# A change to a kernel

A Trainium2 kernel in raw Bass. Each change is traced through the code before it is run; then its result is given, and at the end why.

## The inputs

From the reference program:

~~~python
kernel_name = 'mk_recurrent_d2_jaxref_r8_e3ce61'
~~~

The reference program's inputs, by name, type and shape:

~~~text
L0_attn_x: float32 [16, 256, 128]
L0_attn_phazor: float32 [128, 2]
L0_attn_phazor_init: float32 [128, 2]
L0_attn_last_conv_re: float32 [128]
L0_attn_last_conv_im: float32 [128]
L0_ffn_router_w: float32 [128, 32]
L0_ffn_w_gate: float32 [32, 128, 96]
L0_ffn_w_up: float32 [32, 128, 96]
L0_ffn_w_down: float32 [32, 96, 128]
L0_ffn_sh_gate: float32 [128, 256]
L0_ffn_sh_up: float32 [128, 256]
L0_ffn_sh_down: float32 [256, 128]
L0_ffn_sh_gate_w: float32 [128, 1]
L1_attn_wq: float32 [128, 128]
L1_attn_bq: float32 [128]
L1_attn_wk: float32 [128, 128]
L1_attn_bk: float32 [128]
L1_attn_wv: float32 [128, 128]
L1_attn_bv: float32 [128]
L1_ffn_w_gate: float32 [8, 128]
L1_ffn_w_fc: float32 [8, 64, 128]
L1_ffn_w_proj: float32 [8, 128, 64]
~~~

## The kernel

This version passes the check below. Parts that the changes do not touch are left out, as marked.

~~~python
from contextlib import ExitStack
import concourse.bass as bass
from concourse import mybir
ALU = mybir.AluOpType
ACT = mybir.ActivationFunctionType
AX = mybir.AxisListType
F32 = mybir.dt.float32
BF16 = mybir.dt.bfloat16
I32 = mybir.dt.int32
U32 = mybir.dt.uint32
P = 128
SEQ = 256
NSEQ = 16
NT = NSEQ * SEQ // P
GT = 4
NG = NT // GT
GW = GT * P
E0, I0, TOP0 = 32, 96, 4
ISH = 256
E1, I1 = 8, 64
CH1 = E1 * I1 // P
NH = 2
HT = NT // NH
ST = -(-(HT * P * TOP0 + E0 * (P - 1)) // P // GT) * GT
SG = ST // GT
FSEQ = NSEQ // 2
VW = P + 1
NORM_AT = {-1: 3, 3: 4, 5: 5, 8: 6, 10: 7}
BATCHES = ((0, 2), (2, 2), (4, 1), (5, 1), (6, 1), (7, 1))
BT = 8
PRE, EARLY = 5, 2
EPS = 1e-5
FIRST = 2
SCALE = float(P) ** -0.5
class Chain:
    def __init__(self, eng, sem):
        self.eng, self.sem, self.n, self.base = eng, sem, 0, 0
    def mark(self, ins):
        self.n += 1
        ins.then_inc(self.sem, 1)
        return self.base + self.n
    def after(self, mark):
        self.eng.wait_ge(self.sem, mark)
    def link(self, ins):
        self.after(self.mark(ins))
    def link_beside(self, step, count):
        done = [0]
        def link(ins):
            m = self.mark(ins)
            if done[0] < count:
                step(done[0])
                done[0] += 1
            self.after(m)
        return link
def turned(b):
    return NORM_AT.get(b)
def summed(b):
    for ahead in (2, 1):
        if b >= 0 and turned(b + ahead) is not None:
            return 2 * turned(b + ahead) + 2 - ahead
    return None
def gated(b):
    if b == -1:
        return 0
    for k, (first, count) in enumerate(BATCHES[1:], 1):
        if turned(b - 2) == first + count - 1:
            return k
    return None
def batch_of(b):
    for k, (first, count) in enumerate(BATCHES):
        if first <= b // 2 < first + count:
            return k, b - 2 * first
def rsqrt_steps(nc, link, y, v, h):
    w = y.shape[-1]
    yi, vi, half, t = y.bitcast(I32), v.bitcast(I32), h[:, 0:w], h[:, w:2 * w]
    link(nc.vector.tensor_scalar(yi, vi, 1, None, ALU.logical_shift_right))
    nc.vector.tensor_scalar(half, v, -0.5, None, ALU.mult)
    link(nc.vector.tensor_scalar(yi, yi, -1.0, float(0x5F3759DF), ALU.mult, ALU.add))
    for _ in range(3):
        link(nc.vector.tensor_tensor(t, y, y, ALU.mult))
        link(nc.vector.tensor_tensor(t, t, half, ALU.mult))
        link(nc.vector.scalar_tensor_tensor(out=y, in0=t, scalar=1.5, in1=y, op0=ALU.add, op1=ALU.mult))
def build(nc, x, phazor, phazor_init, last_re, last_im, router_w, w_gate, w_up, w_down, sh_gate, sh_up,
          sh_down, sh_gate_w, wq, bq, wk, bk, wv, bv, w_gate1, w_fc, w_proj, out):
    slot_rows = [nc.dram_tensor(f"slot_rows{r}", [ST * P, P], F32, kind="Internal").ap() for r in range(NH)]
    expert_rows = [nc.dram_tensor(f"expert_rows{r}", [ST * P, P], F32, kind="Internal").ap() for r in range(NH)]
    slot_groups = [t.rearrange("(g p j) d -> g p (j d)", p=P, j=GT) for t in slot_rows]
    expert_groups = [t.rearrange("(g p j) d -> g p (j d)", p=P, j=GT) for t in expert_rows]
    x_rows = x.rearrange("b (t p) d -> p (b t) d", p=P)
    out_rows = out.rearrange("b (t p) d -> b p t d", p=P)
    ctx = ExitStack()
    with ctx:
        def sb(name, shape, dt=F32):
            return ctx.enter_context(nc.sbuf_tensor(name, shape, dt))
        def sem(name):
            return ctx.enter_context(nc.semaphore(name))
        x_tok = sb("x_tok", [P, NT, P])
        xn_tok = sb("xn_tok", [P, NT, P])
        xnT = sb("xnT", [P, NT * P])
        sh_tok = sb("sh_tok", [P, NT, P])
        w_gu = sb("w_gu", [P, E0, 2 * I0])
        w_dn = sb("w_dn", [I0, E0 * P])
        logits = sb("logits", [P, NT, E0 + 1])
        top_w = sb("top_w", [P, NT * TOP0])
        slot_of = sb("slot_of", [P, NT * TOP0], I32)
        tile_expert = sb("tile_expert", [1, NH * ST], I32)
        ident = sb("ident", [P, P])
        ones = sb("ones", [P, P])
        rw = sb("rw", [P, E0 + 1])
        shg = sb("shg", [P, ISH])
        shu = sb("shu", [P, ISH])
        shd = sb("shd", [P, ISH // P, P])
        sh_gate_t = sb("sh_gate_t", [P, NT])
        raw1 = sb("raw1", [P, 3, P])
        raw_fc = sb("raw_fc", [P, CH1, P])
        raw_pr = sb("raw_pr", [P, E1, I1])
        raw_g1 = sb("raw_g1", [E1, P])
        w1T = sb("w1T", [P, 2 * P + 2])
        fcT = sb("fcT", [P, CH1, P])
        prT = sb("prT", [P, CH1, P])
        g1T = sb("g1T", [P, E1])
        bqk = sb("bqk", [P, 2])
# ... lines 123 to 153 left out
        cum_em = route_tmp[:, 1, :].rearrange("p (e t) -> p e t", e=E0)
        pos = route_tmp[:, 2, :].rearrange("p (t e) -> p t e", t=HT)
        not_first = route_tmp[:, 3, :].rearrange("p (e t) -> p e t", e=E0)
        cnt_i = sb("cnt_i", [P, E0], I32)
        tiles_e = sb("tiles_e", [P, E0])
        tile_end = sb("tile_end", [P, E0])
        tile_cmp = sb("tile_cmp", [P, E0])
        tile_ex = sb("tile_ex", [P, 1])
        slot_i = sb("slot_i", [P, HT * TOP0], I32)
        slot_a = sb("slot_a", [P, HT * TOP0], I32)
        hs_t = [sb(f"hs_t{u}", [P, 2, SEQ]) for u in range(2)]
        hs_h = [sb(f"hs_h{u}", [P, 2, SEQ]) for u in range(2)]
        rec = sb("rec", [P, 2, SEQ])
        rows_4 = sb("rows_4", [P, 4, GT * P])
        rows = [rows_4[:, u, :] for u in range(4)]
        eo = [zeros[:, u * GT * P:(u + 1) * GT * P] for u in range(4)]
        exT = [raw_fc[:].rearrange("p c d -> p (c d)"), raw_pr[:].rearrange("p e i -> p (e i)")]
        sg = [sb(f"sg{u}", [P, GT, I0]) for u in range(2)]
        act = [sb(f"act{u}", [P, GT, I0]) for u in range(2)]
        actT = [sb(f"actT{u}", [I0, GT * P]) for u in range(2)]
        gath = [buf[:, u * 2 * TOP0 * P:(u + 1) * 2 * TOP0 * P].rearrange("p (n d) -> p n d", d=P)
                for buf in (onehot[:].rearrange("p n e -> p (n e)"), route_tmp[:].rearrange("p a n -> p (a n)"))
                for u in range(2)]
        hg = [rows_4[:, 2 * u:2 * u + 2, :].rearrange("p a (b n) -> p (a b) n", n=SEQ) for u in range(2)]
        s_rec = tab_tmp
        xn1 = rec[:].rearrange("p c (a d) -> p (c a) d", d=P)
        f_sb = trig[:].rearrange("p a t -> p (a t)")[:, 0:2 * SEQ].rearrange("p (a d) -> p a d", d=P)
        f_act = out_cs[:].rearrange("p c (a d) -> p (c a) d", d=P)
        f_w = [sb(f"f_w{u}", [P, 2 * TOP0]) for u in range(2)]
        st1 = sb("st1", [P, 4, 6])
        mv1 = sb("mv1", [P, 4, 2])
        v1 = sb("v1", [P, 4])
        r1 = sb("r1", [P, 4])
        t1 = sb("t1", [P, 8])
        key_of = hs_h[0][:, 0, :]
        v_sb = [w_gu[:].rearrange("p e n -> p (e n)")[:, u * 2 * VW:(u + 1) * 2 * VW].rearrange("p (a d) -> p a d", a=2)
                for u in range(2)]
        lg1 = sb("lg1", [P, NT, E1])
        g8, g8_i = top8[:, 0:BT, :], top8_i[:, 0:BT, :]
        g8_f = sb("g8_f", [P, BT, 2])
        gd = sb("gd", [P, BT])
        gth = sb("gth", [P, BT])
        gw2 = sb("gw2", [P, BT, 2])
        gates = sb("gates", [P, BT, E1])
        gates2 = sb("gates2", [P, BT, E1])
        gate_parts = sb("gate_parts", [P, BT, P // E1, E1], BF16)
        gT = [logits[:].rearrange("p t e -> p (t e)").bitcast(BF16)[:, u * BT * P:(u + 1) * BT * P]
              for u in range(2)]
        nmx = sb("nmx", [P, 2])
        den = sb("den", [P, 2])
        rden = sb("rden", [P, 2])
        pr = hs_h[1]
        pT = hs_t[1]
        mth = sb("mth", [P, SEQ])
        mg = sb("mg", [P, 2, P])
        o_sb = [sb(f"o_sb{u}", [P, 2, P]) for u in range(2)]
        bv_all, bv_rest = mth[0:3, 0:VW], mg[:].rearrange("p a d -> p (a d)")[0:3, 0:VW]
        bv_parts = o_sb[0][0:3, :, :].rearrange("p a d -> p (a d)").bitcast(BF16)[:, 0:3 * VW].rearrange("p (k d) -> p k d", k=3)
        fin = [raw_fc[:, 2 * u:2 * u + 2, :] for u in range(2)]
        ps = ctx.enter_context(nc.psum_tensor("ps", [P, 8, 512], F32))
        def bank(n, width=512):
            return ps[:, n, 0:width]
        x_in = [sem(f"x_in{g}") for g in range(NG)]
        phz_in = sem("phz_in")
        rw_in = sem("rw_in")
        w_in = sem("w_in")
        we_in = sem("we_in")
        zero_set = sem("zero_set")
        filled = [sem(f"filled{r}") for r in range(NH)]
        pool_c = sem("pool_c")
        sel_in = sem("sel_in")
        dve_link = sem("dve_link")
        act_link = sem("act_link")
        pool_link = sem("pool_link")
        wT_ps = sem("wT_ps")
        wT_sb = sem("wT_sb")
        xn_ready = sem("xn_ready")
        xT_ps = sem("xT_ps")
        xT_sb = sem("xT_sb")
        lg_ps = sem("lg_ps")
        lg_sb = sem("lg_sb")
        tw_in = sem("tw_in")
        tw_exp = sem("tw_exp")
        picked_ready = sem("picked_ready")
        rank_ps = sem("rank_ps")
        ex_ready = sem("ex_ready")
        exT_row = sem("exT_row")
        routed = sem("routed")
        slots_ready = sem("slots_ready")
        sent = [sem(f"sent{r}") for r in range(NH)]
        mag_ready = sem("mag_ready")
        tables = sem("tables")
        decay_ready = sem("decay_ready")
        exp_ready = sem("exp_ready")
        sh_ps = sem("sh_ps")
        sh_silu = sem("sh_silu")
        sh_gated = sem("sh_gated")
        sh_hid = sem("sh_hid")
        sh_dn = sem("sh_dn")
        sh_done = sem("sh_done")
        recurred = sem("recurred")
        s_ps = sem("s_ps")
        s_tok = sem("s_tok")
        rows_in = [sem(f"rows_in{u}") for u in range(4)]
        e_xT = sem("e_xT")
        e_xTs = sem("e_xTs")
        e_gu = sem("e_gu")
        e_sg = sem("e_sg")
        e_act = sem("e_act")
        e_aT = sem("e_aT")
        e_aTs = sem("e_aTs")
        e_dn = sem("e_dn")
        e_out = sem("e_out")
        e_stored = [sem(f"e_stored{u}") for u in range(4)]
        g_in = [sem(f"g_in{u}") for u in range(4)]
        c_f = sem("c_f")
        c_fact = sem("c_fact")
        c_xn = sem("c_xn")
        c_xnT = sem("c_xnT")
        c_xn_kept = sem("c_xn_kept")
        c_lg = sem("c_lg")
        c_lgs = sem("c_lgs")
        d_qk = sem("d_qk")
        d_v = sem("d_v")
        d_h = sem("d_h")
        d_qks = sem("d_qks")
        d_vs = sem("d_vs")
        d_hg = sem("d_hg")
        d_gd = sem("d_gd")
        d_gth = sem("d_gth")
        d_gate = sem("d_gate")
        d_gT = sem("d_gT")
        d_gTs = sem("d_gTs")
        d_gb = sem("d_gb")
        d_hs = sem("d_hs")
        d_s = sem("d_s")
        d_nmx = sem("d_nmx")
        biases = sem("biases")
        parts_zero = sem("parts_zero")
        d_p = sem("d_p")
        d_pT = sem("d_pT")
        d_pTs = sem("d_pTs")
        d_o = sem("d_o")
        d_os = sem("d_os")
        d_rden = sem("d_rden")
        d_moe = sem("d_moe")
        d_mth = sem("d_mth")
        d_fin = sem("d_fin")
        stored = [sem(f"stored{u}") for u in range(2)]
        N_W = 12
        N_FILL = 6
        RANKS_AFTER, IDS_AFTER = 2, 4
        N = NH * SG
        def half_starts(n):
            return n % SG == 0
        def half_ends(n):
            return n % SG == SG - 1
        def turned_s(n):
            b = PRE - 1 + n // 2
            return b if n and n % 2 == 0 and b < NSEQ else None
        def norm_step(n):
            since = n - (NH * SG + 1 - 5 * FSEQ // 2)
            return (since // 5, since % 5) if since >= 0 else (0, -1)
        block = ctx.enter_context(nc.Block())
        @block.sync
        def _(sp):
            for t, (a, b, src) in enumerate(((0, 2, phazor), (2, 4, phazor_init),
                                             (4, 5, last_re.rearrange("(d a) -> d a", a=1)),
                                             (5, 6, last_im.rearrange("(d a) -> d a", a=1)))):
                sp.dma_start(phz[:, a:b], src).then_inc(phz_in, 16)
            for g in range(NG):
                sp.dma_start(x_tok[:, g * GT:(g + 1) * GT, :],
                             x_rows[:, g * GT:(g + 1) * GT, :]).then_inc(x_in[g], 16)
            sp.dma_start(rw[:, 0:E0], router_w).then_inc(rw_in, 16)
            sp.dma_start(rw[:, E0:E0 + 1], sh_gate_w).then_inc(rw_in, 16)
            n = 0
            for dst, src in (
                (raw_g1[:], w_gate1),
                (shg[:], sh_gate),
                (shu[:], sh_up),
                (shd[:], sh_down.rearrange("(c p) h -> p c h", p=P)),
                (raw1[:, 0, :], wq),
                (raw1[:, 1, :], wk),
                (raw1[:, 2, :], wv),
                (bqk[:, 0:1], bq.rearrange("(d a) -> d a", a=1)),
                (bqk[:, 1:2], bk.rearrange("(d a) -> d a", a=1)),
                (bv_r[:], bv.rearrange("(a d) -> a d", a=1)),
                (raw_fc[:], w_fc.rearrange("(c e) i h -> (e i) c h", c=CH1)),
                (raw_pr[:], w_proj.rearrange("e h i -> h e i")),
            ):
                sp.dma_start(dst, src).then_inc(w_in, 16)
                n += 1
            assert n == N_W
            sp.wait_ge(pool_c, 7)
            for k in (1, 2):
                sp.dma_start(expert_sel[k * E1:(k + 1) * E1, :, :], expert_sel[0:E1, :, :]).then_inc(sel_in, 16)
            sp.wait_ge(zero_set, 1)
            for r in range(NH):
                flat = slot_rows[r].rearrange("(p c a n) d -> p c a (n d)", p=P, c=N_FILL, n=GT)
                for c in range(N_FILL):
                    sp.dma_start(flat[:, c, :, :], zeros[:, 0:GW].rearrange("p (a n) -> p a n", a=1)
                                 .to_broadcast([P, ST // GT // N_FILL, GW])).then_inc(filled[r], 16)
                if r == 0:
                    sp.dma_start(w_gu[:, :, 0:I0], w_gate.rearrange("e h i -> h e i")).then_inc(we_in, 16)
                    sp.dma_start(w_gu[:, :, I0:2 * I0], w_up.rearrange("e h i -> h e i")).then_inc(we_in, 16)
                    sp.dma_start(w_dn[:].rearrange("i (e h) -> i e h", e=E0),
                                 w_down.rearrange("e i h -> i e h")).then_inc(we_in, 16)
            def store(r, it, slot):
                sp.wait_ge(e_out, r * SG + it + 1)
                sp.dma_start(expert_groups[r][bass.ds(it, 1), :, :].rearrange("a p n -> (a p) n"),
                             eo[slot]).then_inc(e_stored[slot], 16)
            def load(r, it, slot):
                if not (isinstance(it, int) and it < 4 and r == 0):
                    sp.wait_ge(e_xT, r * SG + it - 4 + 1)
                sp.dma_start(rows[slot], slot_groups[r][bass.ds(it, 1), :, :]
                             .rearrange("a p n -> (a p) n")).then_inc(rows_in[slot], 16)
            LAG = 7
            for r in range(NH):
                if r:
                    for it in range(SG - LAG, SG):
                        store(r - 1, it, it % 4)
                sp.wait_ge(sent[r], 16 * HT * TOP0)
                for it in range(8):
                    load(r, it, it % 4)
                    if it >= LAG:
                        store(r, it - LAG, (it - LAG) % 4)
                with sp.Fori(2, SG // 4) as i:
                    for s in range(4):
                        load(r, i * 4 + s, s)
                        store(r, i * 4 + s - LAG, (s - LAG) % 4)
            def store_out(b, u):
                sp.wait_ge(d_fin, b + 1)
                sp.dma_start(out_rows[bass.ds(b, 1), :, :, :].rearrange("a p t d -> (a p) t d"),
                             fin[u]).then_inc(stored[u], 16)
            for it in range(SG - LAG, SG):
                store(NH - 1, it, it % 4)
            with sp.Fori(0, NSEQ // 2 - 1) as i:
                for u in range(2):
                    store_out(i * 2 + u, u)
            for u in range(2):
                store_out(NSEQ - 2 + u, u)
            for s in range(2):
                sp.wait_ge(stored[s], 16 * NSEQ // 2)
        @block.gpsimd
        def _(pool):
            chain = Chain(pool, pool_link)
            g = nc.gpsimd
            chain.link(g.memset(ident[:], 0.0))
            g.affine_select(out=ident[:], in_=ident[:], compare_op=ALU.not_equal, fill=1.0, base=0,
                            pattern=[[-1, P]], channel_multiplier=1).then_inc(pool_c, 1)
            pool.wait_ge(pool_c, 1)
            chain.link(g.memset(not_before[:], 0.0))
            g.affine_select(out=not_before[:], in_=not_before[:], compare_op=ALU.is_gt, fill=-1.0, base=0,
                            pattern=[[1, P]], channel_multiplier=-1).then_inc(pool_c, 1)
            g.iota(iota_e[:], [[1, E0]], base=0, channel_multiplier=0,
                   allow_small_or_imprecise_dtypes=True).then_inc(pool_c, 1)
            g.iota(iota_t1[:], [[1, SEQ]], base=1, channel_multiplier=0,
                   allow_small_or_imprecise_dtypes=True).then_inc(pool_c, 1)
            g.iota(iota_p[:], [[1, 1]], base=0, channel_multiplier=1,
                   allow_small_or_imprecise_dtypes=True).then_inc(pool_c, 1)
            g.tensor_copy(ident_bf[:], ident[:]).then_inc(pool_c, 1)
            chain.link(g.memset(expert_sel[:], 1.0))
            chain.link(g.affine_select(out=expert_sel[:], in_=expert_sel[:], compare_op=ALU.is_ge, fill=0.0,
                                       base=0, pattern=[[P, CH1], [1, P]], channel_multiplier=-I1))
            g.affine_select(out=expert_sel[:], in_=expert_sel[:], compare_op=ALU.is_ge, fill=0.0,
                            base=I1 - 1, pattern=[[-P, CH1], [-1, P]], channel_multiplier=I1).then_inc(pool_c, 1)
            def scaled(dst, table, by):
                return g.tensor_scalar(dst, table, by, None, ALU.mult)
            def cmul(re, im, ar, ai, br, bi, t0, t1):
                scaled(re, ar, br)
                scaled(im, ai, br)
                scaled(t0, ai, bi)
                chain.link(scaled(t1, ar, bi))
                g.tensor_tensor(re, re, t0, ALU.subtract)
                return g.tensor_tensor(im, im, t1, ALU.add)
            pool.wait_ge(phz_in, 64)
            pool.wait_ge(mag_ready, 1)
            g.memset(trig[:, 0, 0:1], 1.0)
            g.memset(trig[:, 1, 0:1], 0.0)
            g.tensor_copy(trig[:, 0, 1:2], cs[:, 1:2])
            chain.link(g.tensor_copy(trig[:, 1, 1:2], cs[:, 2:3]))
            n = 1
            while n < SEQ:
                last = cmul(trig[:, 0, n + 1:2 * n + 1], trig[:, 1, n + 1:2 * n + 1],
                            trig[:, 0, 1:n + 1], trig[:, 1, 1:n + 1], trig[:, 0, n:n + 1], trig[:, 1, n:n + 1],
                            tab_tmp[:, 0:n], tab_tmp[:, n:2 * n])
                n *= 2
                if n < SEQ:
                    chain.link(last)
            last.then_inc(tables, 1)
            g.memset(gate_parts[:], 0.0).then_inc(parts_zero, 1)
            for r in range(NH):
                pool.wait_ge(filled[r], 16 * N_FILL)
                for t in range(HT):
                    if t in (0, FIRST):
                        pool.wait_ge(slots_ready, r * 2 + 1 + t // FIRST)
                    for k in range(TOP0):
                        n = (r * HT + t) * TOP0 + k
                        g.indirect_dma_start(
                            out=slot_rows[r], out_offset=bass.IndirectOffsetOnAxis(ap=slot_of[:, n:n + 1], axis=0),
                            in_=xn_tok[:, r * HT + t, :], in_offset=None).then_inc(sent[r], 16)
            for b in range(NSEQ):
                r = b // (NSEQ // NH)
                if b % (NSEQ // NH) == 0:
                    for u in range(4):
                        pool.wait_ge(e_stored[u], 16 * (r + 1) * SG // 4)
                if b >= 4:
                    pool.wait_ge(c_f, b - 3)
                for j in range(2 * TOP0):
                    n = b * 2 * TOP0 + j
                    g.indirect_dma_start(
                        out=gath[b % 4][:, j, :], out_offset=None, in_=expert_rows[r],
                        in_offset=bass.IndirectOffsetOnAxis(ap=slot_of[:, n:n + 1], axis=0)).then_inc(g_in[b % 4], 16)
        @block.tensor
        def _(pe):
            pe.wait_ge(pool_c, 1)
            pe.wait_ge(rw_in, 32)
            def logits_of(it):
                pe.wait_ge(xT_sb, it + 1)
                if it >= 2:
                    pe.wait_ge(lg_sb, it - 1)
                for j in range(GT):
                    mm = pe.matmul(ps[:, 2 + it % 2, j * (E0 + 1):(j + 1) * (E0 + 1)],
                                   xnT[:, (it * GT + j) * P:(it * GT + j + 1) * P], rw[:], start=True, stop=True)
                mm.then_inc(lg_ps, 1)
            def ranks(r):
                pe.wait_ge(pool_c, 7)
                w = GT * E0
                for g in range(HT // GT):
                    pe.wait_ge(picked_ready, r * HT // GT + g + 1)
                    of = picked[:, g * GT * TOP0:(g + 1) * GT * TOP0, :].rearrange("p (t k) e -> p t k e", k=TOP0)
                    for to, rows_before in ((6, not_before), (7, ones_bf)):
                        for k in range(TOP0):
                            if to == 6:
                                into, chosen = ps[:, 6, g * w:(g + 1) * w], of[:, :, k, :]
                            else:
                                into = bank(7).rearrange("p (e t) -> p e t", t=HT)[:, :, g * GT:(g + 1) * GT]
                                chosen = of[:, :, k, :].rearrange("p t e -> p e t")
                            mm = pe.matmul(into, rows_before[:], chosen, start=(k == 0), stop=(k == TOP0 - 1))
                mm.then_inc(rank_ps, 1)
            def tile_ids(r):
                pe.wait_ge(ex_ready, r + 1)
                pe.transpose(ps[0:1, 7, 0:ST], tile_ex[0:ST, :], ident[0:ST, 0:ST]).then_inc(exT_row, 1)
            def turn_half(r):
                for it in range(r * NG // NH, (r + 1) * NG // NH):
                    pe.wait_ge(xn_ready, it + 1)
                    if it >= 2:
                        pe.wait_ge(xT_sb, it - 1)
                    for j in range(GT):
                        mm = pe.transpose(ps[:, it % 2, j * P:(j + 1) * P], xn_tok[:, it * GT + j, :], ident[:])
                    mm.then_inc(xT_ps, 1)
                    if it % (NG // NH):
                        logits_of(it - 1)
                logits_of((r + 1) * NG // NH - 1)
            turn_half(0)
            ranks(0)
            pe.wait_ge(w_in, 16 * N_W)
            pe.wait_ge(lg_sb, NG // NH)
            pe.matmul(ps[:, 2, 0:P], raw1[:, 0, :], raw1[:, 1, :], start=True, stop=True)
            pe.transpose(ps[:, 2, P:2 * P], raw1[:, 2, :], ident[:])
            pe.matmul(ps[:, 2, 2 * P:2 * P + 1], raw1[:, 0, :], bqk[:, 1:2], start=True, stop=True)
            pe.matmul(ps[:, 2, 2 * P + 1:2 * P + 2], raw1[:, 1, :], bqk[:, 0:1], start=True,
                      stop=True).then_inc(wT_ps, 1)
            for j in range(CH1):
                last = pe.transpose(ps[:, 3, j * P:(j + 1) * P], raw_fc[:, j, :], ident[:])
            last.then_inc(wT_ps, 1)
            for j in range(CH1):
                last = pe.transpose(ps[:, 4, j * P:(j + 1) * P],
                                    raw_pr[:].rearrange("h e i -> h (e i)")[:, j * P:(j + 1) * P], ident[:])
            last.then_inc(wT_ps, 1)
            pe.transpose(ps[:, 5, 0:E1], raw_g1[:], ident[0:E1, 0:E1])
            pe.matmul(ps[0:3, 5, P:2 * P], ones[0:1, 0:3], bv_r[:], start=True, stop=True)
            pe.matmul(ps[0:3, 5, 2 * P:2 * P + 1], bqk[:, 0:1].to_broadcast([P, 3]), bqk[:, 1:2], start=True,
                      stop=True).then_inc(wT_ps, 1)
            tile_ids(0)
            pe.wait_ge(wT_sb, 4)
            def shared_in(it, u, first=False):
                if not first:
                    pe.wait_ge(sh_hid, it - 1)
                xg = xnT[:, bass.ds(it * SEQ, SEQ)]
                for c in range(2):
                    pe.matmul(ps[:, 2 * u, c * SEQ:(c + 1) * SEQ], shg[:, c * P:(c + 1) * P], xg,
                              start=True, stop=True)
                for c in range(2):
                    mm = pe.matmul(ps[:, 2 * u + 1, c * SEQ:(c + 1) * SEQ], shu[:, c * P:(c + 1) * P], xg,
                                   start=True, stop=True)
                mm.then_inc(sh_ps, 1)
            def shared_out(it, u):
                pe.wait_ge(sh_hid, it + 1)
                if not (isinstance(it, int) and it < 2):
                    pe.wait_ge(sh_done, it - 1)
                for j in range(2):
                    for c in range(2):
                        mm = pe.matmul(ps[:, 4 + u, j * P:(j + 1) * P], hs_h[u][:, c, j * P:(j + 1) * P],
                                       shd[:, c, :], start=(c == 0), stop=(c == 1))
                mm.then_inc(sh_dn, 1)
            def turn_s(b):
                pe.wait_ge(recurred, b + 1)
                if not (isinstance(b, int) and b == 0):
                    pe.wait_ge(s_tok, b)
                for j in range(2):
                    mm = pe.transpose(ps[:, 7, j * P:(j + 1) * P], s_rec[:, j * P:(j + 1) * P], ident[:])
                mm.then_inc(s_ps, 1)
            HS = NSEQ // NH
# ... lines 558 to 578 left out
            pe.wait_ge(we_in, 48)
            pe.wait_ge(routed, NH)
            for b in range(EARLY, PRE):
                turn_s(b)
            def ids(at):
                _, v = nc.values_load_multi_w_load_instructions(
                    tile_expert[0:1, bass.ds(at, GT)], engines=[mybir.EngineType.PE], min_val=0, max_val=E0 - 1,
                    skip_runtime_bounds_check_because="VectorE clamps the ids to E0 - 1")
                return v
            def rows_T(n, slot, fills, first=False):
                pe.wait_ge(rows_in[slot], fills * 16)
                if not first:
                    pe.wait_ge(e_xTs, n)
                for j in range(GT):
                    mm = pe.transpose(ps[:, 0, j * P:(j + 1) * P], rows[slot][:, j * P:(j + 1) * P], ident[:])
                mm.then_inc(e_xT, 1)
            def act_T(n, u, first=False):
                pe.wait_ge(e_act, n + 1)
                if not first:
                    pe.wait_ge(e_aTs, n)
                for j in range(GT):
                    mm = pe.transpose(ps[0:I0, 5, j * P:(j + 1) * P], act[u][:, j, :], ident[:])
                mm.then_inc(e_aT, 1)
            def down(n, u, e, first=False):
                pe.wait_ge(e_aTs, n + 1)
                if not first:
                    pe.wait_ge(e_out, n)
                for j in range(GT):
                    mm = pe.matmul(ps[:, 6, j * P:(j + 1) * P], actT[u][:, j * P:(j + 1) * P],
                                   w_dn[:, bass.ds(e[j] * P, P)], start=True, stop=True)
                mm.then_inc(e_dn, 1)
            def gate_up(n, u, e, first=False):
                pe.wait_ge(e_xTs, n + 1)
                if not first:
                    pe.wait_ge(e_act, n - 1)
                for j in range(GT):
                    mm = pe.matmul(ps[:, 1 + 2 * u + j // 2, (j % 2) * 256:(j % 2) * 256 + 2 * I0],
                                   exT[u][:, j * P:(j + 1) * P],
                                   w_gu[:, bass.ds(e[j], 1), :].rearrange("p a n -> p (a n)"),
                                   start=True, stop=True)
                mm.then_inc(e_gu, 1)
            def turn_xn(p):
                pe.wait_ge(c_xn, p + 1)
                for j in range(4):
                    mm = pe.transpose(ps[:, 7, j * P:(j + 1) * P], xn1[:, j, :], ident[:])
                mm.then_inc(c_xnT, 1)
            def gate_logits(p):
                pe.wait_ge(c_xn_kept, p + 1)
                for j in range(4):
                    mm = pe.matmul(ps[:, 7, 2 * SEQ - (4 - j) * E1:2 * SEQ - (3 - j) * E1],
                                   xn_tok[:, p * 4 + j, :], g1T[:], start=True, stop=True)
                return mm
            def turn_between(p):
                if p:
                    pe.wait_ge(c_lgs, p)
                turn_xn(p)
            def logits_between(p):
                gate_logits(p).then_inc(c_lg, 1)
            def start_half(n):
                rows_T(n, n % 4, n // 4 + 1, n == 0)
                rows_T(n + 1, (n + 1) % 4, (n + 1) // 4 + 1)
                gate_up(n, n % 2, ids(n * GT), n == 0)
            def stage_e(n, turn=None):
                e_down = None if half_starts(n) else ids((n - 1) * GT)
                e_next = None if half_ends(n) else ids((n + 1) * GT)
                if e_next is not None:
                    gate_up(n + 1, (n + 1) % 2, e_next, n == 0)
                if e_next is not None and not half_ends(n + 1):
                    rows_T(n + 2, (n + 2) % 4, (n + 2) // 4 + 1)
                act_T(n, n % 2, n == 0)
                if turn is not None:
                    turn()
                if e_down is not None:
                    down(n - 1, (n - 1) % 2, e_down, n == 1)
                if half_ends(n):
                    down(n, n % 2, ids(n * GT))
# ... lines 655 to 668 left out
            def expert_sum(b, u, first):
                pe.wait_ge(d_hs, b + 1)
                if not first:
                    pe.wait_ge(d_fin, b)
                for j in range(2):
                    for c in range(CH1):
                        mm = pe.matmul(ps[:, 3, j * P:(j + 1) * P], hg[u][:, c, j * P:(j + 1) * P], prT[:, c, :],
                                       start=(c == 0), stop=(c == CH1 - 1))
                mm.then_inc(d_moe, 1)
            def turn_gates(k):
                pe.wait_ge(d_gate, k + 1)
                for j in range(4 * BATCHES[k][1]):
                    mm = pe.matmul(ps[:, j // 4, (j % 4) * P:(j % 4 + 1) * P],
                                   gate_parts[:, j, :, :].rearrange("p a e -> p (a e)"), ident_bf[:],
                                   start=True, stop=True)
                mm.then_inc(d_gT, 1)
            pe.wait_ge(sel_in, 32)
            pe.wait_ge(biases, 2)
            def turned_rows(b):
                return xn_tok[:, b * 2:b * 2 + 2, :]
            def project(b):
                pe.wait_ge(c_xn_kept, b // 2 + 1)
                if b:
                    pe.wait_ge(d_nmx, b)
                pe.matmul(ps[:, 6, 0:SEQ], w1T[:, 0:P], turned_rows(b), start=True, stop=True).then_inc(d_qk, 1)
            def values(b):
                if b:
                    pe.wait_ge(d_vs, b)
                for j in range(2):
                    pe.matmul(ps[:, 7, j * VW:(j + 1) * VW], ones_bf[:], bv_rows[:], start=True, stop=False)
                    mm = pe.matmul(ps[:, 7, j * VW:(j + 1) * VW], turned_rows(b)[:, j, :], w1T[:, P:P + VW],
                                   start=False, stop=True)
                mm.then_inc(d_v, 1)
            def scores(b):
                pe.wait_ge(d_qks, b + 1)
                for j in range(2):
                    mm = pe.matmul(ps[:, 6, j * SEQ:(j + 1) * SEQ], key_of[:, j * P:(j + 1) * P], turned_rows(b),
                                   start=True, stop=True)
                mm.then_inc(d_s, 1)
            def hidden_of(b):
                if b:
                    pe.wait_ge(d_hg, b)
                for c in range(CH1):
                    mm = pe.matmul(ps[:, 4 + c // 2, (c % 2) * SEQ:(c % 2 + 1) * SEQ], fcT[:, c, :], turned_rows(b),
                                   start=True, stop=True)
                mm.then_inc(d_h, 1)
            def turn_shares(b):
                pe.wait_ge(d_p, b + 1)
                if b:
                    pe.wait_ge(d_os, b)
                for k in range(2):
                    for j in range(2):
                        mm = pe.transpose(ps[:, 2, k * SEQ + j * P:k * SEQ + (j + 1) * P],
                                          pr[:, j, k * P:(k + 1) * P], ident[:])
                mm.then_inc(d_pT, 1)
            def spread_gates(b, batch, place):
                pe.wait_ge(d_gTs, batch + 1)
                for c in range(CH1):
                    mm = pe.matmul(ps[:, c // 2, (c % 2) * SEQ:(c % 2 + 1) * SEQ], expert_sel[:, c, :],
                                   gT[batch % 2][:, place * SEQ:(place + 1) * SEQ], start=True, stop=True)
                mm.then_inc(d_gb, 1)
            def output(b, u):
                pe.wait_ge(d_pTs, b + 1)
                for j in range(2):
                    for k in range(2):
                        mm = pe.matmul(ps[:, 2, j * P:(j + 1) * P], pT[:, k, j * P:(j + 1) * P],
                                       v_sb[u][:, k, 0:P], start=(k == 0), stop=(k == 1))
                mm.then_inc(d_o, 1)
# ... lines 737 to 765 left out
        def _(sc):
# ... lines 767 to 776 left out
            def copy_logits(it):
                sc.wait_ge(lg_ps, it + 1)
                a.copy(logits[:, it * GT:(it + 1) * GT, :].rearrange("p t e -> p (t e)"),
                       bank(2 + it % 2, GT * (E0 + 1))).then_inc(lg_sb, 1)
            def exp_top(r):
                sc.wait_ge(tw_in, r + 1)
                a.activation(tw[:], tw[:], ACT.Exp).then_inc(tw_exp, 1)
            def copy_half(r):
                for it in range(r * NG // NH, (r + 1) * NG // NH):
                    sc.wait_ge(xT_ps, it + 1)
                    a.copy(xnT[:, it * GW:(it + 1) * GW], bank(it % 2)).then_inc(xT_sb, 1)
                    if it % (NG // NH):
                        copy_logits(it - 1)
                copy_logits((r + 1) * NG // NH - 1)
                sc.wait_ge(lg_sb, (r + 1) * NG // NH)
                a.activation(sh_gate_t[:, r * HT:(r + 1) * HT], logits[:, r * HT:(r + 1) * HT, E0],
                             ACT.Sigmoid).then_inc(sh_gated, 1)
            copy_half(0)
            exp_top(0)
            sc.wait_ge(wT_ps, 4)
            a.copy(w1T[:], bank(2, 2 * P + 2)).then_inc(wT_sb, 1)
            a.copy(fcT[:].rearrange("p a b -> p (a b)"), bank(3)).then_inc(wT_sb, 1)
            a.copy(prT[:].rearrange("p a b -> p (a b)"), bank(4)).then_inc(wT_sb, 1)
            a.copy(g1T[:], bank(5, E1))
            a.copy(bv_all, ps[0:3, 5, P:P + VW]).then_inc(wT_sb, 1)
            def stage_s(it, u):
                sc.wait_ge(sh_ps, it + 1)
                if it >= 2:
                    sc.wait_ge(sh_hid, it - 1)
                a.activation(hs_t[u][:].rearrange("p a t -> p (a t)"), bank(2 * u), ACT.Silu).then_inc(sh_silu, 1)
            def copy_s(b):
                sc.wait_ge(s_ps, b + 1)
                a.copy(xnT[:, bass.ds(b * SEQ, SEQ)], ps[:, 7, 0:SEQ]).then_inc(s_tok, 1)
            for it in range(NSEQ):
                if it == NSEQ // NH:
                    copy_half(1)
                    for b in range(EARLY):
                        copy_s(b)
                stage_s(it, it % 2)
                if it == NSEQ // NH + RANKS_AFTER:
                    exp_top(1)
            for b in range(EARLY, PRE):
                copy_s(b)
            def copy_xT(n, u):
                sc.wait_ge(e_xT, n + 1)
                if not (isinstance(n, int) and n < 2):
                    sc.wait_ge(e_gu, n - 1)
                a.copy(exT[u], bank(0)).then_inc(e_xTs, 1)
            def silu_gate(n, u):
                sc.wait_ge(e_gu, n + 1)
                if not (isinstance(n, int) and n < 2):
                    sc.wait_ge(e_act, n - 1)
                a.activation(sg[u][:].rearrange("p (a b) i -> p a b i", a=2),
                             ps[:, 1 + 2 * u:3 + 2 * u, :].rearrange("p a (b i) -> p a b i", b=2)[:, :, :, 0:I0],
                             ACT.Silu).then_inc(e_sg, 1)
            def copy_out(n, slot, rnd):
                sc.wait_ge(e_dn, n + 1)
                if not (isinstance(rnd, int) and rnd == 0):
                    sc.wait_ge(e_stored[slot], rnd * 16)
                a.copy(eo[slot], bank(6)).then_inc(e_out, 1)
            for r in range(NH):
                sc.wait_ge(filled[r], 16 * N_FILL)
            def copy_aT(n, u):
                sc.wait_ge(e_aT, n + 1)
                if not (isinstance(n, int) and n < 2):
                    sc.wait_ge(e_dn, n - 1)
                a.copy(actT[u][:], ps[0:I0, 5, :]).then_inc(e_aTs, 1)
            def silu_f(p):
                sc.wait_ge(c_f, 2 * p + 2)
                a.activation(f_act, f_sb, ACT.Silu).then_inc(c_fact, 1)
            def copy_xn(p):
                sc.wait_ge(c_xnT, p + 1)
                a.copy(xn_tok[:, bass.ds(p * 4, 4), :].rearrange("p a d -> p (a d)"), bank(7)).then_inc(c_xn_kept, 1)
            def copy_gate_logits(p):
                a.copy(lg1[:, bass.ds(p * 4, 4), :].rearrange("p a e -> p (a e)"),
                       ps[:, 7, 2 * SEQ - 4 * E1:2 * SEQ]).then_inc(c_lgs, 1)
            def logits_between(p, count):
                sc.wait_ge(c_lg, count)
                copy_gate_logits(p)
            def start_half(n):
                copy_xT(n, n % 2)
                copy_xT(n + 1, (n + 1) % 2)
                silu_gate(n, n % 2)
            def stage_e(n, turn=None, after=None):
                if not half_ends(n):
                    silu_gate(n + 1, (n + 1) % 2)
                if not half_ends(n) and not half_ends(n + 1):
                    copy_xT(n + 2, n % 2)
                copy_aT(n, n % 2)
                if turn is not None:
                    turn()
                if not half_starts(n):
                    copy_out(n - 1, (n - 1) % 4, (n - 1) // 4)
                if half_ends(n):
                    copy_out(n, n % 4, n // 4)
                if after is not None:
                    after()
            def tanh_gates(k):
                sc.wait_ge(d_gd, k + 1)
                a.activation(gth[:], gd[:], ACT.Tanh, scale=0.5).then_inc(d_gth, 1)
            for n in range(N):
                q, step = norm_step(n)
                turn = after = None
                if turned_s(n) is not None:
                    turn = lambda: copy_s(turned_s(n))
                if q == 0 and step == 0:
                    sc.wait_ge(sent[0], 16 * HT * TOP0)
                if q and step == 1:
                    turn = lambda: copy_xn(q - 1)
                if q and step == 2:
                    turn = lambda: logits_between(q - 1, q)
                if step == 2:
                    after = lambda: silu_f(q)
                if step == 0 and q == FSEQ // 2 - 1:
                    after = lambda: tanh_gates(0)
                if half_starts(n):
                    start_half(n)
                stage_e(n, turn, after)
            sc.wait_ge(sent[1], 16 * HT * TOP0)
            def tanh_f(p):
                sc.wait_ge(c_f, 2 * p + 2)
                a.activation(f_act, f_sb, ACT.Tanh, scale=0.5).then_inc(c_fact, 1)
            def tanh_moe(b, first):
                sc.wait_ge(d_moe, b + 1)
                if not first:
                    sc.wait_ge(d_fin, b)
                a.activation(mth[:], bank(3, SEQ), ACT.Tanh, scale=0.5).then_inc(d_mth, 1)
            def weigh_output(b, u):
                sc.wait_ge(d_rden, b + 1)
                sc.wait_ge(d_o, b + 1)
                if b >= 2:
                    sc.wait_ge(d_fin, b - 1)
                for j in range(2):
                    last = a.activation(o_sb[u][:, j, :], ps[:, 2, j * P:(j + 1) * P], ACT.Copy,
                                        scale=rden[:, j:j + 1])
                last.then_inc(d_os, 1)
            sc.wait_ge(biases, 2)
            def shift_projected(b):
                sc.wait_ge(d_qk, b + 1)
                if b:
                    sc.wait_ge(d_s, b)
                a.activation(key_of, ps[:, 6, 0:SEQ], ACT.Identity, bias=w1T[:, 2 * P + 1:2 * P + 2],
                             scale=-SCALE).then_inc(d_qks, 1)
            def keep_values(b, u):
                sc.wait_ge(d_v, b + 1)
                if b >= 2:
                    sc.wait_ge(d_o, b - 1)
                a.copy(v_sb[u], ps[:, 7, 0:2 * VW].rearrange("p (a d) -> p a d", a=2)).then_inc(d_vs, 1)
            shift_projected(0)
            keep_values(0, 0)
            for b in range(NSEQ):
                u = b % 2
                sc.wait_ge(d_nmx, b + 1)
                for j in range(2):
                    last = a.activation(pr[:, j, :], pr[:, j, :], ACT.Exp,
                                        bias=nmx[:, j:j + 1], scale=-1.0, accum_out=den[:, j:j + 1])
                last.then_inc(d_p, 1)
                batch, place = batch_of(b)
                if place == 0:
                    sc.wait_ge(d_gT, batch + 1)
                    n = BATCHES[batch][1]
                    a.copy(gT[batch % 2][:, 0:n * 2 * SEQ],
                           ps[:, 0:n, :].rearrange("p a n -> p (a n)")).then_inc(d_gTs, 1)
                if b + 1 < NSEQ:
                    shift_projected(b + 1)
                sc.wait_ge(d_h, b + 1)
                if b >= 2:
                    sc.wait_ge(d_moe, b - 1)
                a.activation(hg[u], ps[:, 4:6, :].rearrange("p a (b n) -> p (a b) n", b=2),
                             ACT.Gelu).then_inc(d_hg, 1)
                if turned(b - 2) is not None:
                    sc.wait_ge(d_v, b + 2)
                    copy_gate_logits(turned(b - 2))
                if b + 1 < NSEQ:
                    keep_values(b + 1, 1 - u)
                sc.wait_ge(d_pT, b + 1)
                a.copy(pT[:].rearrange("p a b -> p (a b)"), bank(2)).then_inc(d_pTs, 1)
                if b:
                    tanh_moe(b - 1, b == 1)
                if b and gated(b - 1) is not None:
                    tanh_gates(gated(b - 1))
                if turned(b + 1) is not None:
                    tanh_f(turned(b + 1))
                if turned(b - 1) is not None:
                    copy_xn(turned(b - 1))
                weigh_output(b, u)
            tanh_moe(NSEQ - 1, False)
        @block.vector
        def _(dve):
            v = nc.vector
            chain = Chain(dve, dve_link)
            link = chain.link
            v.memset(zeros[:, 0:GW], 0.0).then_inc(zero_set, 1)
            v.memset(ones_bf[:], 1.0)
            v.memset(ones[:], 1.0)
            link(v.memset(not_first, 1.0))
            link(v.memset(not_first[:, :, 0:1], 0.0))
            def row_stats(t):
                if t % GT == 0:
                    dve.wait_ge(x_in[t // GT], 16)
                return v.bn_stats(stats[:, t, :], x_tok[:, t, :])
            def norm0(r, beside=None):
                beside = beside or (lambda k: None)
                T0, T1 = r * HT, (r + 1) * HT
                for t in range(T0, T1):
                    last = row_stats(t)
                    if t % 4 == 3:
                        beside((t - T0) // 4)
# ... lines 985 to 995 left out
                for t in range(T0, T1):
                    last = v.tensor_scalar(xn_tok[:, t, :], x_tok[:, t, :], mean[:, t:t + 1], rstd[:, t:t + 1],
                                           ALU.subtract, ALU.mult)
                    if t % GT == GT - 1:
# ... lines 1000 to 1074 left out
            def shared_hidden(it):
                u = it % 2
                dve.wait_ge(sh_silu, it + 1)
                if it >= 2:
                    dve.wait_ge(sh_dn, it - 1)
                v.tensor_tensor(hs_h[u][:].rearrange("p a t -> p (a t)"), hs_t[u][:].rearrange("p a t -> p (a t)"),
                                bank(2 * u + 1), ALU.mult).then_inc(sh_hid, 1)
            def shared_gated(it):
                dve.wait_ge(sh_dn, it + 1)
                v.tensor_tensor(sh_tok[:, it * 2:it * 2 + 2, :],
                                ps[:, 4 + it % 2, 0:SEQ].rearrange("p (a d) -> p a d", a=2),
                                sh_gate_t[:, it * 2:it * 2 + 2].rearrange("p (n a) -> p n a", a=1)
                                .to_broadcast([P, 2, P]), ALU.mult).then_inc(sh_done, 1)
            def shared_step(it):
                shared_hidden(it)
                if it % HS:
                    shared_gated(it - 1)
            def twice(row):
                return row.rearrange("p (a t) -> p a t", a=1).to_broadcast([P, 2, SEQ])
# ... lines 1094 to 1127 left out
            HS = NSEQ // NH
# ... lines 1129 to 1154 left out
            def hidden(n, u):
                dve.wait_ge(e_sg, n + 1)
                if not (isinstance(n, int) and n < 2):
                    dve.wait_ge(e_aT, n - 1)
                v.tensor_tensor(act[u][:].rearrange("p (a b) i -> p a b i", a=2),
                                sg[u][:].rearrange("p (a b) i -> p a b i", a=2),
                                ps[:, 1 + 2 * u:3 + 2 * u, :].rearrange("p a (b i) -> p a b i", b=2)[:, :, :, I0:2 * I0],
                                ALU.mult).then_inc(e_act, 1)
            def sum_step(b, n, marks):
                w, j, k = f_w[b % 2], n % 2, n // 2
                if n == 0:
                    link(v.tensor_copy(w[:], top_w[:, b * 2 * TOP0:(b + 1) * 2 * TOP0]))
                    dve.wait_ge(g_in[b % 4], 16 * 2 * TOP0 * (b // 4 + 1))
                into = f_sb[:, 2 * (b % 2) + j, :]
                if k:
# ... lines 1170 to 1177 left out
            def sum_experts(b):
                marks = []
                for n in range(2 * TOP0):
                    sum_step(b, n, marks)
            def row(b, j):
                return x_tok[:, b * 2 + j, :]
            def mix(p, tanh):
                dve.wait_ge(c_fact, p + 1)
                if tanh:
                    link(v.scalar_tensor_tensor(out=f_sb, in0=f_act, scalar=1.0, in1=f_sb, op0=ALU.add, op1=ALU.mult))
                dve.wait_ge(s_tok, NSEQ)
                link(v.tensor_tensor(f_sb, f_sb if tanh else f_act, xnT[:, p * 2 * SEQ:(p + 1) * 2 * SEQ]
                                     .rearrange("p (a d) -> p a d", d=P), ALU.mult))
                xb = x_tok[:, p * 4:(p + 1) * 4, :]
                link(v.scalar_tensor_tensor(out=xb, in0=f_sb, scalar=0.5 if tanh else 1.0, in1=xb,
                                            op0=ALU.mult, op1=ALU.add))
            def stats1(p):
                for j in range(4):
                    last = v.bn_stats(st1[:, j, :], row(p * 2, j))
                link(last)
                for j in range(4):
                    last = v.bn_aggr(mv1[:, j, :], st1[:, j, :])
                link(last)
            def rstd1(beside=None):
                marks = []
                lk = link if beside is None else chain.link_beside(lambda n: sum_step(beside, n, marks), 2 * TOP0)
                lk(v.tensor_scalar(v1[:], mv1[:, :, 1], EPS, None, ALU.add))
                rsqrt_steps(nc, lk, r1[:], v1[:], t1[:])
            def norm1(p):
                if p:
                    dve.wait_ge(c_xnT, p)
                for j in range(4):
                    last = v.tensor_scalar(xn1[:, j, :], row(p * 2, j), mv1[:, j, 0:1], r1[:, j:j + 1],
                                           ALU.subtract, ALU.mult)
                last.then_inc(c_xn, 1)
            def each(w, nt):
                return w.rearrange("p (t a) -> p t a", a=1).to_broadcast([P, nt, E1])
# ... lines 1215 to 1282 left out
            def least(b, u):
                dve.wait_ge(d_s, b + 1)
                dve.wait_ge(d_vs, b + 1)
                for j in range(2):
                    last = v.tensor_scalar(pr[:, j, :], ps[:, 6, j * SEQ:(j + 1) * SEQ], v_sb[u][:, j, P:VW], None,
                                           ALU.add, ALU.min, accum_out=nmx[:, j:j + 1])
                last.then_inc(d_nmx, 1)
            def gate_hidden(b, u):
                dve.wait_ge(d_gb, b + 1)
                dve.wait_ge(d_hg, b + 1)
                v.tensor_tensor(hg[u], hg[u], ps[:, 0:2, :].rearrange("p a (b n) -> p (a b) n", b=2),
                                ALU.mult).then_inc(d_hs, 1)
# ... lines 1295 to 1321 left out
_INS = ['L0_attn_x', 'L0_attn_phazor', 'L0_attn_phazor_init', 'L0_attn_last_conv_re', 'L0_attn_last_conv_im',
# ... lines 1323 to 1325 left out
_OUTS = [((NSEQ, SEQ, P), 'float32')]
def kernel(**inputs):
# ... lines 1328 to 1333 left out
    for name in _INS:
        a = _np.ascontiguousarray(inputs[name])
        arrays[f"in_{name}_dram"] = a
        args.append(nc.dram_tensor(f"in_{name}_dram", a.shape, _mybir.dt.from_np(a.dtype), kind="ExternalInput").ap())
    for i, (shape, dtype) in enumerate(_OUTS):
        dt = _mybir.dt.from_np(_np.dtype(dtype))
        args.append(nc.dram_tensor(f"out_{i}_dram", shape, dt, kind="ExternalOutput").ap())
# ... lines 1341 to 1345 left out
~~~

## The check

Each version is built for the chip and then run in the instruction-level simulator with its race detector on. The run must end, and the outputs must be finite and agree with the reference within bounds. A version can fail by a data race, a semaphore race, a deadlock, NaN or inf, wrong values, a read of memory that it has not written, or a refusal by the build. The simulator fills memory that was never written with NaN and refuses most reads of bytes that still belong to an earlier tile. The race detector takes semaphore waits and drains, with what follows from them, as order. Queue order serves between TensorE's matmuls and transposes, except in the row-tile case below; on another engine it does not order a compute instruction's write after an earlier compute instruction's read, whatever the distance. It also counts as data races, when nothing orders them, two engines on one PSUM bank and 32-partition quadrant, reads included; two matmuls from different row tiles of one tiling mode into one bank and quadrant; and two Pool instructions in which different Q7 cores both read or both write the same 16 partitions, the cores being counted from each operand's start partition. A wait on an engine's compute instruction covers its earlier compute instructions. Most reads of SBUF or PSUM bytes last written under another tensor's name are refused, padding included.

## Change 1, to the kernel above

~~~diff
--- before.py
+++ after.py
@@ -30,6 +30,7 @@
 BT = 8
 PRE, EARLY = 5, 2
 EPS = 1e-5
+FLIGHT = 2
 FIRST = 2
 SCALE = float(P) ** -0.5
 class Chain:
@@ -240,7 +241,7 @@
         exT_row = sem("exT_row")
         routed = sem("routed")
         slots_ready = sem("slots_ready")
-        sent = [sem(f"sent{r}") for r in range(NH)]
+        sent = [[sem(f"sent{r}_{u}") for u in range(FLIGHT)] for r in range(NH)]
         mag_ready = sem("mag_ready")
         tables = sem("tables")
         decay_ready = sem("decay_ready")
@@ -372,7 +373,8 @@
                 if r:
                     for it in range(SG - LAG, SG):
                         store(r - 1, it, it % 4)
-                sp.wait_ge(sent[r], 16 * HT * TOP0)
+                for u in range(FLIGHT):
+                    sp.wait_ge(sent[r][u], 16 * HT * TOP0 // FLIGHT)
                 for it in range(8):
                     load(r, it, it % 4)
                     if it >= LAG:
@@ -449,9 +451,12 @@
                         pool.wait_ge(slots_ready, r * 2 + 1 + t // FIRST)
                     for k in range(TOP0):
                         n = (r * HT + t) * TOP0 + k
+                        nth, u = (n - r * HT * TOP0) // FLIGHT, n % FLIGHT
+                        if nth:
+                            pool.wait_ge(sent[r][u], 16 * nth)
                         g.indirect_dma_start(
                             out=slot_rows[r], out_offset=bass.IndirectOffsetOnAxis(ap=slot_of[:, n:n + 1], axis=0),
-                            in_=xn_tok[:, r * HT + t, :], in_offset=None).then_inc(sent[r], 16)
+                            in_=xn_tok[:, r * HT + t, :], in_offset=None).then_inc(sent[r][u], 16)
             for b in range(NSEQ):
                 r = b // (NSEQ // NH)
                 if b % (NSEQ // NH) == 0:
@@ -459,6 +464,8 @@
                         pool.wait_ge(e_stored[u], 16 * (r + 1) * SG // 4)
                 if b >= 4:
                     pool.wait_ge(c_f, b - 3)
+                if b:
+                    pool.wait_ge(g_in[(b - 1) % 4], 16 * 2 * TOP0 * ((b - 1) // 4 + 1))
                 for j in range(2 * TOP0):
                     n = b * 2 * TOP0 + j
                     g.indirect_dma_start(
@@ -880,7 +887,8 @@
                 if turned_s(n) is not None:
                     turn = lambda: copy_s(turned_s(n))
                 if q == 0 and step == 0:
-                    sc.wait_ge(sent[0], 16 * HT * TOP0)
+                    for u in range(FLIGHT):
+                        sc.wait_ge(sent[0][u], 16 * HT * TOP0 // FLIGHT)
                 if q and step == 1:
                     turn = lambda: copy_xn(q - 1)
                 if q and step == 2:
@@ -892,7 +900,8 @@
                 if half_starts(n):
                     start_half(n)
                 stage_e(n, turn, after)
-            sc.wait_ge(sent[1], 16 * HT * TOP0)
+            for u in range(FLIGHT):
+                sc.wait_ge(sent[1][u], 16 * HT * TOP0 // FLIGHT)
             def tanh_f(p):
                 sc.wait_ge(c_f, 2 * p + 2)
                 a.activation(f_act, f_sb, ACT.Tanh, scale=0.5).then_inc(c_fact, 1)
~~~

### Trace

1. The hunks in order.
 - Constants: `FLIGHT = 2` is added at module level.
 - Semaphores: `sent` becomes a 2 by 2 list, `sent{r}_{u}`, in place of two semaphores.
 - Sync: the single wait on `sent[r]` before the loads of `slot_rows[r]` becomes two waits.
 - GpSimd scatter: `nth, u` are computed, a wait on `sent[r][u]` is added when `nth` is nonzero, and the increment goes to `sent[r][u]`.
 - GpSimd gather: for `b >= 1`, a wait on `g_in[(b - 1) % 4]` is added before the eight gathers.
 - ScalarE: the wait on `sent[0]` at `q == 0 and step == 0`, and the wait on `sent[1]` after the stage loop, each become two waits.
 No buffer, shape, PSUM bank or operand changes.

2. Semaphore budget. The printed declarations give `x_in` 8, then 5 singles to 13, `filled` to 15, 5 to 20, `wT_ps` to `lg_sb` to 27, `tw_in` to `slots_ready` to 35. `sent` now has 4, giving 39. The table semaphores give 43, the `sh_` ones 49, `recurred`, `s_ps` and `s_tok` 52, `rows_in` 56, the nine `e_` singles 65, `e_stored` and `g_in` 73, the `c_` ones 80, `d_qk` to `d_nmx` 95, two more 97, `d_p` to `d_fin` 106, and `stored` 108. The Trainium skill's overview states 256 hardware semaphores per NeuronCore, and some of the 256 are reserved. The new names `sent0_0`, `sent0_1`, `sent1_0` and `sent1_1` collide with nothing printed.

3. Constants for the scatter. NT = 16 * 256 / 128 = 32, HT = 16 and TOP0 = 4, so each half issues 64 scatters. `n = (r * HT + t) * TOP0 + k` starts at 0 for r = 0 and 64 for r = 1. With m = n - 64r, `nth` = m // 2. Because 64 is even, `n % 2` equals m % 2 in both halves.

4. First trips, r = 0. m = 0: nth 0, u 0, no wait, issue on `sent[0][0]`. m = 1: nth 0, u 1, no wait, issue. m = 2: nth 1, u 0, wait `sent[0][0] >= 16`; one DMA has been issued on it, so the wait can be met. m = 3: wait `sent[0][1] >= 16`, again one issued. Middle trip, m = 33: nth 16, u 1, wait 256; the earlier ones with odd m are 1, 3, ..., 31, which is 16 DMAs and 256. Last trip, m = 63: nth 31, wait 496; the odd m below 63 number 31, and 31 * 16 = 496. Every wait asks exactly for what has been issued on that semaphore.

5. Could an intermediate value be met by two different DMAs in flight? When `pool` waits for 16 * nth on `sent[r][u]`, exactly nth DMAs carry that semaphore, and the next is issued only after the wait. So at most one DMA per semaphore is outstanding. The Trainium skill's DMA page warns that two DMAs in flight sharing one semaphore can pass an intermediate wait early, and asks for one semaphore per slot in flight; this code has that form. No ambiguous increment arises.

6. Totals. After r = 0 each semaphore holds 32 * 16 = 512. Sync and ScalarE wait for `16 * HT * TOP0 // FLIGHT` = 16 * 64 // 2 = 512 on both u = 0 and u = 1. Both together cover all 64 scatters. Half r = 1 is the same with its own pair, and its first two trips skip the wait on fresh semaphores.

7. Does the sync engine still order the loads after the scatter? `load(r, it, ...)` is issued on the same sequencer after both waits, so reads of `slot_rows[r]` follow every row write. The fill DMAs are still waited for through `pool.wait_ge(filled[r], 16 * N_FILL)`, whose line is untouched.

8. Does ScalarE still protect `xn_tok`? The scatters read `xn_tok[:, r * HT + t, :]`, and `copy_xn(p)` writes rows 4p to 4p + 3. ST: 8192 + 4064 = 12256 over 128 rounds up to 96, divisible by 4, so SG = 24 and N = 48. `since = n - 29`, so q = 0, step = 0 comes at n = 29. The last n = 47 gives since 18, q = 3, step 3. In that loop `copy_xn(q - 1)` runs for p = 0, 1, 2, rows 0 to 11, all in the first half, after both waits at n = 29. The rest, starting at p = 3, runs after the loop and the two waits on `sent[1][u]`; rows from 16 belong to the second half and are covered by those.

9. Variable capture. The ScalarE loop now binds `u` inside the `for n` body. The lambdas use `n`, `q`, and fixed functions, not `u`, and each runs within the same trip in `stage_e`. The later `for b` loop sets `u = b % 2` before use. On sync, `store` takes `slot` as an argument, so the new `u` reaches nothing. On GpSimd the scatter's `u` is overwritten by `for u in range(4)` before `e_stored[u]` is used.

10. Gather waits. b = 0: none. b = 1: `g_in[0] >= 128 * 1`; the eight gathers of b = 0 supply 128. b = 4: `c_f >= 1`, then `g_in[3] >= 128` from b = 3. b = 5: `g_in[0] >= 128 * (4 // 4 + 1)` = 256, from b = 0 and b = 4. b = 15: `g_in[2] >= 128 * (14 // 4 + 1)` = 512, from b = 2, 6, 10, 14. Each equals the total issued on that semaphore at that point.

11. Can the extra waits close a cycle? A scatter or gather wait depends only on DMAs already issued by the same queue, whose issue conditions have passed. Nothing else must run for them to land. `c_f` for b - 3 comes from DVE's sum of gather b - 4, whose gathers are all issued and by then waited for. The `e_stored` wait at b = 8 depends on PE, ScalarE, DVE and sync expert work in half 1; that work needs the second scatter, which sits earlier on the GpSimd queue. The added gather wait at b = 8 comes after it and needs only `g_in[3]` at 256. No cycle forms.

12. Could the DVE waits on `g_in` be confused? `sum_step` waits `g_in[b % 4] >= 16 * 2 * TOP0 * (b // 4 + 1)`. The next use of that slot, b + 4, is issued only after `c_f >= b + 1`, which the DVE sums lead to. The counts there are unaltered, and a second waiter on a semaphore that is never cleared takes nothing from it.

13. A remaining use of `sent[r]` as a bare semaphore in a left-out line would break the build. The printed uses are all converted; the left-out parts of `route`, `recurrence` and others show no such line, and nothing is assumed about them.

14. Weighing. The change only adds order and splits one count into two exact ones. The riskiest place is ScalarE's overwrite of `xn_tok` by `copy_xn`; `sc.wait_ge(sent[0][u], 16 * HT * TOP0 // FLIGHT)` over both u, at 512 each, covers the scatters of the first half. The forecast is a pass.

Verdict before the run: it passes the check (chance of passing: 96 in 100).

### Result

The version passed the check. It also gave the right result on a Trainium2 chip.

## Why change 1 passed

A near version failed with a semaphore race:

~~~text
SemaphoreRace: Pool (I-458) waits for semaphore $135 sent0 >= 16, which can be met by Pool (I-449) (incremented it to 16) and also by Pool (I-455) (incremented it to 48): on hardware the wait may pass after either.
~~~

From that version to this one:

~~~diff
--- before.py
+++ after.py
@@ -31,5 +31,5 @@
 PRE, EARLY = 5, 2
 EPS = 1e-5
-IN_FLIGHT = 3
+FLIGHT = 2
 FIRST = 2
 SCALE = float(P) ** -0.5
@@ -242,5 +242,5 @@
         routed = sem("routed")
         slots_ready = sem("slots_ready")
-        sent = [sem(f"sent{r}") for r in range(NH)]
+        sent = [[sem(f"sent{r}_{u}") for u in range(FLIGHT)] for r in range(NH)]
         mag_ready = sem("mag_ready")
         tables = sem("tables")
@@ -374,5 +374,6 @@
                     for it in range(SG - LAG, SG):
                         store(r - 1, it, it % 4)
-                sp.wait_ge(sent[r], 16 * HT * TOP0)
+                for u in range(FLIGHT):
+                    sp.wait_ge(sent[r][u], 16 * HT * TOP0 // FLIGHT)
                 for it in range(8):
                     load(r, it, it % 4)
@@ -451,9 +452,10 @@
                     for k in range(TOP0):
                         n = (r * HT + t) * TOP0 + k
-                        if n - r * HT * TOP0 >= IN_FLIGHT:
-                            pool.wait_ge(sent[r], 16 * (n - r * HT * TOP0 - IN_FLIGHT + 1))
+                        nth, u = (n - r * HT * TOP0) // FLIGHT, n % FLIGHT
+                        if nth:
+                            pool.wait_ge(sent[r][u], 16 * nth)
                         g.indirect_dma_start(
                             out=slot_rows[r], out_offset=bass.IndirectOffsetOnAxis(ap=slot_of[:, n:n + 1], axis=0),
-                            in_=xn_tok[:, r * HT + t, :], in_offset=None).then_inc(sent[r], 16)
+                            in_=xn_tok[:, r * HT + t, :], in_offset=None).then_inc(sent[r][u], 16)
             for b in range(NSEQ):
                 r = b // (NSEQ // NH)
@@ -886,5 +888,6 @@
                     turn = lambda: copy_s(turned_s(n))
                 if q == 0 and step == 0:
-                    sc.wait_ge(sent[0], 16 * HT * TOP0)
+                    for u in range(FLIGHT):
+                        sc.wait_ge(sent[0][u], 16 * HT * TOP0 // FLIGHT)
                 if q and step == 1:
                     turn = lambda: copy_xn(q - 1)
@@ -898,5 +901,6 @@
                     start_half(n)
                 stage_e(n, turn, after)
-            sc.wait_ge(sent[1], 16 * HT * TOP0)
+            for u in range(FLIGHT):
+                sc.wait_ge(sent[1][u], 16 * HT * TOP0 // FLIGHT)
             def tanh_f(p):
                 sc.wait_ge(c_f, 2 * p + 2)
~~~

The easiest place to break is the new throttle inside the scatter loop. It waits on intermediate values of a semaphore that DMAs raise by 16. `u = n % FLIGHT` with `pool.wait_ge(sent[r][u], 16 * nth)` keeps it sound: at each such wait exactly `nth` DMAs carry that semaphore, and the next is issued only afterwards. Two scatters can be outstanding, but on different semaphores.

The near version kept one `sent[r]` and, with `IN_FLIGHT = 3`, waited for 16 with three scatters issued. The message says `sent0 >= 16` can be met by Pool I-449 (to 16) and by I-455 (to 48), which fits the first and third scatter. The message shows such a case, and the Trainium skill's DMA page gives the ground: up to 16 engines finish independently, so DMAs sharing a semaphore can fill an intermediate count, and it asks for one semaphore per slot in flight.

The kernel before the change also put 64 scatters on one `sent[r]`, but waited only for the full `16 * HT * TOP0` = 1024, which no subset can reach. The split totals are again full ones: 32 DMAs on each, 512.

The gather waits also ask for everything issued so far on their semaphore: 128 at b = 1, 256 at b = 5, 512 at b = 15.

The trace in hindsight. The forecast was right. Step 5 decided it, on the counts of step 4: 16 at m = 2, 256 at m = 33 and 496 at m = 63, each equal to what had been issued on that semaphore. One clause of step 13 is false, the one which says that the left-out parts show no such line: they are not printed, so they cannot show it. The totals of 512, the 108 printed semaphores, and SG = 24 with q = 0, step = 0 at n = 29 all recount. Steps 11 and 12 rest partly on left-out lines of `sum_step`, where `c_f` should be raised. Step 13 left open a remaining bare use of `sent[r]`; the clean build and run settle that, and the absence of a deadlock in the simulator. The separate chip run gave the right result.

To carry over. When a change adds waits on partial counts of a DMA semaphore, check at each wait that every increment it does not count is ordered after the wait, or after the increments that it counts; a value equal to everything issued so far, with the next issued only after the wait, meets this. To keep k DMAs in flight under such waits, give each slot its own semaphore and recount the final totals per semaphore.
